# Audio tower: smoothing, two gated scan layers, routed mixture-of-experts feed-forward

A Trainium2 kernel in raw Bass, and a series of changes to it. Each change is traced through the code, then its result is given.

The kernel handles two batch rows per pair; each pair runs `SLOTS` = 36 feed-forward slots, three tiles of `M` = 12 blocks. While pair i is in its feed-forward slots, the `CHAIN` table interleaves the last steps of pair i and the early steps (smoothing, scans, normalisation, routing) of pair i+1. A prologue walks `CHAIN` for pair 0 together with `PREPARE`, which loads, transposes, folds and splits the weights. PE writes chain products into two alternating `ch_ps` banks, ACT and the Vector engine evacuate and transform them, GpSimd computes low parts and statistics, and SP moves data, including the routing weights staged through `comb_dram` into the four-slot ring `cb`. Counting semaphores, whose targets `nth` computes per pair, order all engines.

## The inputs

The reference program's inputs, by name, type and shape:

~~~text
x: float32 [16, 128, 750]
L0_tok_W: float32 [256, 128]
L0_tok_b: float32 [256]
L0_attn_Wd: float32 [2, 256, 64]
L0_attn_bd: float32 [2, 64]
L0_attn_Wi: float32 [2, 256, 64]
L0_attn_bi: float32 [2, 64]
L0_attn_A_log: float32 [2, 64]
L0_attn_Wo: float32 [2, 64, 256]
L0_attn_bo: float32 [2, 256]
L0_attn_Ws: float32 [2, 64, 256]
L0_attn_bs: float32 [2, 256]
L0_attn_gamma: float32 [256]
L0_attn_beta: float32 [256]
L0_ffn_router_w: float32 [16, 256]
L0_ffn_correction_bias: float32 [16]
L0_ffn_gate_w: float32 [16, 256, 64]
L0_ffn_up_w: float32 [16, 256, 64]
L0_ffn_down_w: float32 [16, 64, 256]
L0_ffn_shared_gate_w: float32 [512, 256]
L0_ffn_shared_up_w: float32 [512, 256]
L0_ffn_shared_down_w: float32 [256, 512]
~~~

## The kernel

This version passes the check below. Parts that the changes do not touch are left out, as marked.

~~~python
from contextlib import ExitStack
import concourse.bass as bass
from concourse import mybir
F32 = mybir.dt.float32
F32R = mybir.dt.float32r
ALU = mybir.AluOpType
ACT = mybir.ActivationFunctionType
AX = mybir.AxisListType
CHAIN = {
    0.0: [(0, "y", (1, 0))],
    0.5: [(0, "y", (1, 1))],
    1.0: [(0, "ln2_stats", 1)],
    1.5: [(1, "ewma", 0)],
    2.0: [(0, "ln2_norm", 1)],
    2.5: [(1, "ewma", 1)],
    3.0: [(0, "x2t", (1, 0))],
    3.5: [(0, "x2t", (1, 1)), (1, "tok", 0)],
    4.0: [(0, "logit", 1), (1, "tok", 1)],
    4.5: [(0, "logit_t", 1), (1, "ln1_stats", 0)],
    5.0: [(1, "tok", 2)],
    5.5: [(1, "tok", 3), (0, "route_scores", 1)],
    6.5: [(1, "spread", 0), (0, "route_groups", 1)],
# ... lines 23 to 60 left out
    30.0: [(1, "x2t", (0, 1))],
    30.5: [(1, "logit", 0)],
    31.0: [(1, "logit_t", 0)],
    32.0: [(1, "route_scores", 0)],
    33.0: [(1, "route_groups", 0)],
    34.0: [(1, "route_pick", 0)],
    35.0: [(1, "route_weights", 0)],
    35.5: [(1, "comb_store", 0)],
}
PREPARE = {
    0.0: [("tokw", 0)],
    3.5: [("tokw", 1)],
    4.0: [("tokw", 2), ("routed", 0)],
    4.5: [("softplus", 0)],
    5.0: [("routed", 1)],
    6.5: [("fold", 1)],
    8.0: [("fold", 2), ("fold", 3), ("fold", 4), ("routed", 2)],
    9.0: [("shared", 0)],
    9.5: [("shared", 1)],
    10.0: [("routed", 3)],
    11.0: [("shared", 2)],
    12.0: [("shared", 3)],
    13.5: [("routed", 4)],
    14.0: [("shared", 4)],
    15.0: [("shared", 5)],
    17.0: [("routed", 5)],
    26.5: [("staged", 0)],
}
def audio_tower_kernel(nc, x, tok_w, tok_b, wd, bd, wi, bi, a_log, wo, bo, ws, bs, router_w, corr_bias,
                       gate_w, up_w, down_w, sh_gate_w, sh_up_w, sh_down_w, out):
    B, C, T = x.shape
    D = tok_w.shape[0]
    N = wd.shape[2]
    E, _, H = gate_w.shape
    HS = sh_gate_w.shape[0]
    P = 128
    NP = B // 2
    TT = 500
    NT = 2 * T // TT
    TP = 125
    SUB = TT // TP
    NJ = NT * SUB
    KD = D // P
    MS = HS // P
    MR = E * H // P
    M = MS + MR
    NG, EG = 4, E // 4
    SLOTS = NT * M
    ALPHA = 0.1
    EPS = 1e-5
    BIG = 3e38
    RING = 4
    LAG = 2
    W_IN, W_FOLD = 6 + 1, 4 + 2 + 4 + 4 + 1
    assert C == P and D == 2 * P and 2 * N == P and 2 * H == P and 2 * T == NT * TT and M == 12
    with ExitStack() as ctx:
        def sb(name, shape, dt=F32):
            return ctx.enter_context(nc.sbuf_tensor(name, shape, dt))
        def ps(name, shape):
            return ctx.enter_context(nc.psum_tensor(name, shape, F32))
        def sem(name):
            return ctx.enter_context(nc.semaphore(name))
# ... lines 123 to 130 left out
        ends10 = sb("ends10", [P, 2, 2])
        xn2 = sb("xn2", [TP, SUB, D])
        rb = sb("rb", [P, 2, TT])
        x_hi = sb("x_hi", [P, NT, KD, TT], F32R)
        x_lo = sb("x_lo", [P, NT, KD, TT], F32R)
        zt = sb("zt", [P, T])
        ut = sb("ut", [P, T])
        t1 = sb("t1", [P, T])
        t2 = sb("t2", [P, T])
        states = sb("states", [P, 2, T], F32R)
        blocks = sb("blocks", [P, 4, TT])
        sg, hid = blocks[:, 0:2, :], blocks[:, 2:4, :]
        hid_hi = sb("hid_hi", [P, 3, TT], F32R)
        hid_lo = sb("hid_lo", [P, 3, TT], F32R)
        cb = sb("cb", [P, RING, TT])
        rstd_dram = nc.dram_tensor("rstd_scratch", (NT, TT), F32, kind="Internal").ap()
        comb_dram = nc.dram_tensor("comb_scratch", (NT, E, TT), F32, kind="Internal").ap()
        ident = sb("ident", [P, P])
        tokwT = sb("tokwT", [P, D])
# ... lines 150 to 160 left out
        LO = 2 * E
# ... lines 162 to 208 left out
        CH = E * H
# ... lines 210 to 220 left out
        u_ps = ps("u_ps", [P, 2, 512])
        ch_ps = ps("ch_ps", [P, 2, 512])
        d_ps = ps("d_ps", [P, SUB, D])
        fold_ps = [g_ps[:, 0, :], g_ps[:, 1, :], u_ps[:, 0, :], u_ps[:, 1, :],
                   d_ps[:, 0:2, :].rearrange("p j d -> p (j d)")]
        shared_ps = fold_ps + [d_ps[:, 2:4, :].rearrange("p j d -> p (j d)")]
        S = {name: sem(name) for name in (
            "x_in0", "x_in1", "zeroed", "zeroed_rw", "ones_done", "w_tok", "w_pre", "w_in", "w_fold", "w_routed0", "w_routed1", "w_routed2", "w_shared0",
            "w_shared1", "ident_done", "const_done", "fold_mm", "fold_ev", "wo_hi_done", "g_hi_done", "rw_hi_done", "spa", "spa_dve",
            "routed_hi", "routed_lo", "shared_mm", "shared_hi", "shared_lo",
            "ends_done", "scan_done", "ew_done", "tok_mm", "tok_ev", "st1", "aggr1", "rstd1", "rstd_st", "rb0", "rb1",
            "pre_mm", "z_ev", "u_ev", "abs_done", "relu_done", "exp_done", "ln_done",
            "delta_done", "decay_done", "drive_done", "ssm_done", "st_hi", "st_lo", "carry_mm", "carry_ev",
            "row_mm", "row_ev", "res_done", "y_mm", "y_ev", "st2", "aggr2", "rstd2", "xn2", "x2t_mm",
            "xhi_done", "xlo_done", "logit_mm", "logit_ev", "logt_mm", "logit_half", "logit_sum", "score_exp", "route", "comb_tr",
            "comb_st", "cb0", "cb1", "cb2", "cb3", "gate_mm", "up_mm", "down_mm", "silu_done", "t_done",
            "hid_done", "hi_done", "lo_done", "fin_done", "out0", "out1", "out2")}
        OUT = [S["out0"], S["out1"], S["out2"]]
        def nth(pair, per_pair, n):
            return pair * per_pair + n
        def wait(eng, name, value):
            if not (isinstance(value, int) and value <= 0):
                eng.wait_ge(S[name], value)
        def inc(ins, name):
            return ins.then_inc(S[name], 1)
        ZU = [1, 3, 4]
        ROUTE = {"scores": 0, "groups": 10, "pick": 18, "weights": 26}
        NROUTE = 30
        NAGGR = 7
        def reads_of(step, arg, pair):
# ... lines 251 to 261 left out
            if step == "x2t":
                return [("xlo_done", nth(pair, 6, 2 * arg[0] + arg[1] + 1))]
            if step == "logit":
                return [("logit_ev", nth(pair, 3, arg + 1))]
            if step == "logit_t":
                return [("logit_sum", nth(pair, 3, arg + 1))]
            return None
        PE_STEPS = ("tok", "pre", "carry", "class_row", "y", "x2t", "logit", "logit_t")
        in_order = [(which, step, arg) for at in sorted(CHAIN) for which, step, arg in CHAIN[at] if step in PE_STEPS]
        bank_of = {(step, arg): n % 2 for n, (_, step, arg) in enumerate(in_order)}
        last_in = [None, None]
        def ch(step, arg):
            return ch_ps[:, bank_of[step, arg], :]
        def banks_at_loop(pair):
            for which, step, arg in in_order:
                last_in[bank_of[step, arg]] = (step, arg, pair + which - 1)
        def chain_at(at, pair, have_next, have_this=True):
            for which, step, arg in CHAIN.get(at, ()):
                if which == 1 and have_next:
                    yield step, arg, pair + 1
                if which == 0 and have_this:
                    yield step, arg, pair
        def shared_part(n):
            if n < 2 * KD:
                pair_ = ((gate_hi, gate_lo), (up_hi, up_lo))[n // KD]
                return [w[:, n % KD, 0:HS].rearrange("p (m c) -> p m c", m=MS) for w in pair_]
            return [w[:, 0:MS, (n % KD) * P:(n % KD + 1) * P] for w in (down_hi, down_lo)]
        def shared_view(n):
            return shared_ps[n].rearrange("p (m c) -> p m c", m=MS)
        def pieces(s):
            got = []
            for b in range(2):
                lo, hi = max(s * TT, b * T), min((s + 1) * TT, (b + 1) * T)
                if lo < hi:
                    got.append((b, lo - b * T, hi - lo, lo - s * TT))
            return got
        def cols(j):
            return j // (NJ // 2), (j % (NJ // 2)) * TP
# ... lines 300 to 303 left out
        def _(sp):
# ... lines 305 to 321 left out
            def routed_chunk(n):
# ... lines 323 to 329 left out
                else:
                    m0 = (n - 2 * KD) * MR // 2
                    rows_ = down_w.rearrange("e h d -> (e h) d").rearrange("(m p) d -> p m d", p=P)
                    sp.dma_start(chunk[n % NT].rearrange("p (m d) -> p m d", d=D),
                                 rows_[:, m0:m0 + MR // 2, :]).then_inc(sm, 16)
            for n in range(NT):
                routed_chunk(n)
            for n, w in enumerate((sh_gate_w, sh_up_w)):
                sp.dma_start(sh_raw[n].rearrange("p (m c) -> p m c", m=MS),
                             w.rearrange("(m p) c -> p m c", p=P)).then_inc(S[f"w_shared{n}"], 16)
            def prepare(what, n):
                if what == "routed" and 1 <= n < NT:
                    routed_chunk(n - 1 + NT)
                    if n == NT - 1:
                        routed_chunk(n + NT)
                elif what == "shared" and n == KD:
                    sp.wait_ge(S["shared_mm"], KD)
                    sp.dma_start(sh_raw[2].rearrange("p (k n) -> p k n", k=KD),
                                 sh_down_w.rearrange("(k p) n -> p k n", p=P)).then_inc(S["w_shared0"], 16)
            def load_x(pair):
                wait(sp, "ew_done", nth(pair - 1, 2, 2))
                for b in range(2):
                    sp.dma_start(x_in[:, b, :], x_v[pair][:, b, :]).then_inc(S[f"x_in{b}"], 16)
            def store(pair, t):
                wait(sp, "fin_done", nth(pair, 2 * NT, 2 * t + 2))
                sp.dma_start(out_v[pair, t], h2[:, t * SUB:(t + 1) * SUB, :]).then_inc(OUT[t], 16)
            def spread(s, pair):
                wait(sp, "rstd1", nth(pair, NT, s + 1))
                sp.dma_start(rstd_dram[s].rearrange("(j p) -> p j", p=TP), rstd[0][:],
                             allow_slow_non_contiguous=True).then_inc(S["rstd_st"], 16)
                wait(sp, "rstd_st", nth(pair, 16 * NT, 16 * (s + 1)))
                sp.dma_start(rb[:, s % 2, :], rstd_dram[s].partition_broadcast(P)).then_inc(S[f"rb{s % 2}"], 16)
            def store_comb(t, pair):
                wait(sp, "comb_tr", nth(pair, NT, t + 1))
                for q in range(4):
                    n = min(32, TP - 32 * q)
                    sp.dma_start(comb_dram[t].rearrange("e (j p) -> e j p", p=TP)[:, :, 32 * q:32 * q + n],
                                 wT[32 * q:32 * q + E, :, 0:n]).then_inc(S["comb_st"], 16)
            def chain(step, arg, pair):
                if step == "comb_store":
                    store_comb(arg, pair)
                elif step == "spread":
                    spread(arg, pair)
            def load_comb(pair, t, m):
                if m == 0:
                    wait(sp, "comb_st", nth(pair, 64 * NT, 64 * (t + 1)))
                else:
                    wait(sp, "t_done", nth(pair, NT * MR, t * MR + m - RING + 1))
                for a in range(2):
                    sp.dma_start(cb[a * H:(a + 1) * H, m % RING, :],
                                 comb_dram[t, 2 * m + a].partition_broadcast(H)).then_inc(S[f"cb{m % RING}"], 16)
            def iteration(pair, have_next, first=False):
                if have_next:
                    load_x(pair + 1)
                for idx in range(SLOTS):
                    t, m = divmod(idx, M)
                    if m < MR:
                        load_comb(pair, t, m)
                    if m == 2 and idx > M:
                        store(pair, t - 1)
                    elif m == 2 and not first:
                        store(pair - 1, NT - 1)
                    for half in (0.0, 0.5):
                        for step, arg, of in chain_at(idx + half, pair, have_next):
                            chain(step, arg, of)
            for at in sorted({*CHAIN, *PREPARE}):
                for what, n in PREPARE.get(at, ()):
                    prepare(what, n)
                for step, arg, of in chain_at(at, -1, True, have_this=False):
                    chain(step, arg, of)
            iteration(0, True, first=True)
            with sp.Fori(1, NP - 1) as i:
                iteration(i, True)
            iteration(NP - 1, False)
            store(NP - 1, NT - 1)
            for t in range(NT):
                sp.wait_ge(OUT[t], 16 * NP)
        @block.gpsimd
        def _(pool):
            pool.memset(ident[:], 0.0).then_inc(S["ident_done"], 1)
            pool.wait_ge(S["ident_done"], 1)
            pool.affine_select(out=ident[:], in_=ident[:], compare_op=ALU.not_equal, fill=1.0, base=0,
                               pattern=[[-1, P]], channel_multiplier=1).then_inc(S["ident_done"], 1)
            def prepare(what, n):
                if what == "routed":
                    hi_p, lo_p = routed_parts[n]
                    pool.wait_ge(S["routed_hi"], n + 1)
                    inc(pool.tensor_tensor(lo_p, chunk[n % NT], hi_p.bitcast(F32), ALU.subtract), "routed_lo")
            def chain(step, arg, pair):
                if step == "ewma":
                    wait(pool, "scan_done", nth(pair, 4, 2 * arg + 2))
                    inc(pool.tensor_tensor(ew[:, arg, :], ew[:, arg, :], x_in[:, arg, :], ALU.add), "ew_done")
                elif step in ("ln1_stats", "ln2_stats"):
                    n = int(step[2]) - 1
                    wait(pool, f"aggr{n + 1}", nth(pair, NT * NAGGR, NAGGR * (arg + 1)))
                    if n == 0:
                        wait(pool, "rstd_st", nth(pair, 16 * NT, 16 * arg))
                    else:
                        wait(pool, "xn2", nth(pair, 3, arg))
                    inc(pool.tensor_tensor(rstd[n][:], mv[n][:, :, 1], mhalf[:], ALU.pow), f"rstd{n + 1}")
                elif step == "residual":
                    wait(pool, "row_ev", nth(pair, 1, 1))
                    hv = h_tok[:, 2 * arg:2 * arg + 2, :]
                    row = rows[:, arg // 3, :].unsqueeze(1).broadcast_to([TP, 2, D])
                    inc(pool.tensor_tensor(hv, hv, row, ALU.add), "res_done")
            def ffn(pair, idx):
                wait(pool, "hi_done", nth(pair, SLOTS, idx + 1))
                wait(pool, "down_mm", nth(pair, SLOTS, idx - 2))
                inc(pool.tensor_tensor(hid_lo[:, idx % 3, :], hid[:, idx % 2, :],
                                       hid_hi[:, idx % 3, :].bitcast(F32), ALU.subtract), "lo_done")
            def iteration(pair, have_next):
                for idx in range(SLOTS):
                    for half in (0.0, 0.5):
                        for step, arg, of in chain_at(idx + half, pair, have_next):
                            chain(step, arg, of)
                    ffn(pair, idx)
            inc(pool.memset(rw[:].bitcast(F32), 0.0), "zeroed_rw")
            pool.wait_ge(S["const_done"], 2)
            for at in sorted({*CHAIN, *PREPARE}):
                for what, n in PREPARE.get(at, ()):
# ... lines 450 to 457 left out
        def _(act):
            act.dma_start(tokb_bc[:], tok_b.partition_broadcast(TP)).then_inc(S["w_tok"], 16)
            act.dma_start(tokb_col[:, :].unsqueeze(2), tok_b.rearrange("(k p a) -> p k a", p=P, a=1),
                          allow_slow_non_contiguous=True).then_inc(S["w_pre"], 16)
            for half in (vecs[0:N, :], vecs[N:P, :]):
                for n, a in enumerate((bd, bi, a_log)):
                    act.dma_start(half[:, 2 * n:2 * n + 2], a.rearrange("l n -> n l"),
                                  allow_slow_non_contiguous=True).then_inc(S["w_in"], 16)
            act.dma_start(corr_bc[:], corr_bias.partition_broadcast(TP)).then_inc(S["w_in"], 16)
            for n, (a, dst) in enumerate(((bo, brow[:]), (bs, rows[:, 0, :]))):
                act.dma_start(bcol[:, :, n:n + 1], a[0].rearrange("(k p a) -> p k a", p=P, a=1),
                              allow_slow_non_contiguous=True).then_inc(S["w_fold"], 16)
                act.dma_start(dst, a[1].partition_broadcast(TP)).then_inc(S["w_fold"], 16)
            act.dma_start(rraw, router_w[:, :]).then_inc(S["w_fold"], 16)
            def prepare(what, n):
                if what == "softplus":
                    act.wait_ge(S["w_in"], 16 * W_IN)
                    inc(act.activation(spt[:, 0:2], vecs[:, 4:6], ACT.Abs), "spa")
                    act.wait_ge(S["spa"], 1)
                    inc(act.activation(spt[:, 2:4], spt[:, 0:2], ACT.Exp, scale=-1.0), "spa")
                    act.wait_ge(S["spa"], 2)
                    inc(act.activation(spt[:, 0:2], spt[:, 2:4], ACT.Ln, bias=1.0), "spa")
                elif what == "routed":
                    act.wait_ge(S[f"w_routed{n % NT}"], 16 * (n // NT + 1))
                    inc(act.activation(routed_parts[n][0], chunk[n % NT], ACT.Copy), "routed_hi")
                elif what == "shared":
                    act.wait_ge(S["shared_mm"], n + 1)
                    inc(act.activation(shared_part(n)[0], shared_view(n), ACT.Copy), "shared_hi")
            def chain(step, arg, pair):
                if step == "pre" and arg[0] == 1:
                    s = arg[1]
                    wait(act, "pre_mm", nth(pair, 6, 3 + s + 1))
                    wait(act, "ssm_done", nth(pair, 2, 1))
                    for b, c0, n, at in pieces(s):
                        inc(act.activation(zt[b * N:(b + 1) * N, c0:c0 + n], ch(step, arg)[0:N, at:at + n],
                                           ACT.Copy), "z_ev")
                elif step == "split":
                    layer, b = arg
                    own = slice(b * N, (b + 1) * N)
                    wait(act, "ssm_done", nth(pair, 2, layer + 1))
                    if layer == 0:
                        wait(act, "y_mm", nth(pair - 1, 6, 6))
                    else:
                        wait(act, "pre_mm", nth(pair, 6, 6))
                    inc(act.activation(states[own, b, :], t1[own, :], ACT.Copy), "st_hi")
                elif step == "ssm_log":
                    bz = vecs[:, 0:1] if arg == 0 else bias1s[:, 0:1]
                    wait(act, "z_ev", nth(pair, 8, 4 * arg + 4))
                    if arg == 0:
                        wait(act, "row_mm", nth(pair - 1, 1, 1))
                        wait(act, "st_lo", nth(pair - 1, 4, 4))
                    else:
                        wait(act, "st_lo", nth(pair, 4, 2))
                        wait(act, "carry_ev", nth(pair, 1, 1))
                    inc(act.activation(t1[:], zt[:], ACT.Abs, bias=bz), "abs_done")
                    wait(act, "abs_done", nth(pair, 2, arg + 1))
                    inc(act.activation(t1[:], t1[:], ACT.Exp, scale=-1.0), "exp_done")
                    wait(act, "exp_done", nth(pair, 2, arg + 1))
                    inc(act.activation(t1[:], t1[:], ACT.Ln, bias=1.0), "ln_done")
                elif step == "ssm_decay":
                    wait(act, "delta_done", nth(pair, 2, arg + 1))
                    inc(act.activation(zt[:], t2[:], ACT.Exp, scale=nspa[:, arg:arg + 1]), "decay_done")
                elif step == "x2t":
                    t, k = arg
                    wait(act, "x2t_mm", nth(pair, 6, 2 * t + k + 1))
                    if k == 0:
                        wait(act, "up_mm", nth(pair - 1, SLOTS, M * (t + 1)))
                    inc(act.activation(x_hi[:, t, k, :], ch(step, arg)[:, 0:TT], ACT.Copy), "xhi_done")
                elif step == "logit":
                    wait(act, "logit_mm", nth(pair, 3, arg + 1))
                    wait(act, "logt_mm", nth(pair, 3, arg))
                    inc(act.activation(logT[0:LO + E, :], ch(step, arg)[0:LO + E, 0:TT], ACT.Copy), "logit_ev")
                elif step == "logit_t":
                    wait(act, "logit_sum", nth(pair, 3, arg + 1))
                    inc(act.activation(sc[:], sc[:], ACT.Exp, scale=-1.0), "score_exp")
            def ffn(pair, idx):
                wait(act, "gate_mm", nth(pair, SLOTS, idx + 1))
                wait(act, "hid_done", nth(pair, SLOTS, idx - 1))
                inc(act.activation(sg[:, idx % 2, :], g_ps[:, idx % 2, 0:TT], ACT.Silu), "silu_done")
            def ffn_hi(pair, idx):
                wait(act, "hid_done", nth(pair, SLOTS, idx + 1))
                wait(act, "down_mm", nth(pair, SLOTS, idx - 2))
                inc(act.activation(hid_hi[:, idx % 3, :], hid[:, idx % 2, :], ACT.Copy), "hi_done")
            def iteration(pair, have_next):
                for idx in range(SLOTS):
                    for step, arg, of in chain_at(idx + 0.0, pair, have_next):
                        chain(step, arg, of)
                    ffn(pair, idx)
                    for step, arg, of in chain_at(idx + 0.5, pair, have_next):
                        chain(step, arg, of)
                    ffn_hi(pair, idx)
# ... lines 549 to 558 left out
        def _(dve):
# ... lines 560 to 566 left out
            dve.wait_ge(S["const_done"], 2)
            def prepare(what, n):
                lo_, hi_ = slice(0, N), slice(N, P)
                if what == "tokw" and n == 0:
# ... lines 571 to 634 left out
                elif what == "staged":
                    dve.wait_ge(S["routed_lo"], 2 * NT)
            def routed(ins, pair, tile, n):
                inc(ins, "route")
                wait(dve, "route", nth(pair, 3 * NROUTE, NROUTE * tile + n))
            def chain(step, arg, pair):
                if step == "ewma":
                    b = arg
                    wait(dve, f"x_in{b}", nth(pair, 16, 16))
                    inc(dve.tensor_scalar(ends10[:, b, :], x_in[:, b, 0:T:T - 1], 1.0 / ALPHA, None, ALU.mult),
                        "ends_done")
                    wait(dve, "ends_done", nth(pair, 2, b + 1))
                    wait(dve, "tok_mm", nth(pair - 1, 6, 3 * (b + 1)))
                    wait(dve, "pre_mm", nth(pair - 1, 6, 3))
                    decay = c09[:, 0:1].broadcast_to([P, T])
                    inc(dve.tensor_tensor_scan(ew[:, b, :], decay, x_in[:, b, :], ends10[:, b, 0:1],
                                               ALU.mult, ALU.add), "scan_done")
                    wait(dve, "scan_done", nth(pair, 4, 2 * b + 1))
                    inc(dve.tensor_tensor_scan(x_in[:, b, T - 1::-1], decay, x_in[:, b, T - 1::-1],
                                               ends10[:, b, 1:2], ALU.mult, ALU.add), "scan_done")
                elif step == "tok":
                    wait(dve, "tok_mm", nth(pair, 6, arg + 1))
                    wait(dve, "y_ev", nth(pair - 1, 6, arg + 1))
                    hv = h_tok[:, 2 * arg:2 * arg + 2, :]
                    inc(dve.tensor_tensor(hv, ch(step, arg)[0:TP, :].rearrange("p (j d) -> p j d", d=D),
                                          tokb_bc[:, :].unsqueeze(1).broadcast_to([TP, 2, D]), ALU.add), "tok_ev")
                    wait(dve, "tok_ev", nth(pair, 6, arg + 1))
                    if arg % 2 == 0:
                        wait(dve, "aggr1", nth(pair, NT * NAGGR, NAGGR * (arg // 2)))
                    for j in range(2):
                        inc(dve.bn_stats(stats[0][:, (2 * arg + j) % SUB, :], hv[:, j, :]), "st1")
                elif step in ("ln1_stats", "ln2_stats"):
                    n = int(step[2]) - 1
                    wait(dve, f"st{n + 1}", nth(pair, NJ, SUB * (arg + 1)))
                    wait(dve, "rstd1" if n == 0 else "xn2", nth(pair, 3, arg))
                    st, sq, a = stats[n], halves[n], f"aggr{n + 1}"
                    v0 = NAGGR * arg
# ... lines 672 to 680 left out
                elif step == "ln2_norm":
                    wait(dve, "rstd2", nth(pair, 3, arg + 1))
                    wait(dve, "x2t_mm", nth(pair, 6, 2 * arg))
                    for j in range(SUB):
                        last = dve.tensor_scalar(xn2[:, j, :], h2[:, arg * SUB + j, :], mv[1][:, j, 0:1],
                                                 rstd[1][:, j:j + 1], ALU.subtract, ALU.mult)
                    inc(last, "xn2")
                elif step == "pre":
                    layer, s = arg
                    wait(dve, "pre_mm", nth(pair, 6, 3 * layer + s + 1))
                    wait(dve, "ssm_done", nth(pair, 2, layer))
                    if layer == 0:
                        wait(dve, f"rb{s % 2}", nth(pair, 16 * (2 - s % 2), 16 * (s // 2 + 1)))
                    for b, c0, n, at in pieces(s):
                        for dst, src, name in ((zt, slice(0, N), "z_ev"), (ut, slice(N, P), "u_ev")):
                            out_, in_ = dst[b * N:(b + 1) * N, c0:c0 + n], ch(step, arg)[src, at:at + n]
                            if layer == 0:
                                inc(dve.scalar_tensor_tensor(out_, in_, cb0[src, :], rb[src, s % 2, at:at + n],
                                                             ALU.add, ALU.mult), name)
                            elif name == "u_ev":
                                inc(dve.tensor_copy(out_, in_), name)
                elif step == "ssm_log":
# ... lines 703 to 707 left out
                elif step == "ssm_decay":
                    wait(dve, "ln_done", nth(pair, 2, arg + 1))
                    wait(dve, "relu_done", nth(pair, 2, arg + 1))
                    inc(dve.tensor_tensor(t2[:], t1[:], t2[:], ALU.add), "delta_done")
                    bu = vecs[:, 2:3] if arg == 0 else bias1s[:, 1:2]
                    wait(dve, "delta_done", nth(pair, 2, arg + 1))
                    wait(dve, "u_ev", nth(pair, 8, 4 * arg + 4))
                    inc(dve.scalar_tensor_tensor(ut[:], ut[:], bu, t2[:], ALU.add, ALU.mult), "drive_done")
                elif step == "ssm_scan":
                    wait(dve, "decay_done", nth(pair, 2, arg + 1))
                    wait(dve, "drive_done", nth(pair, 2, arg + 1))
                    inc(dve.tensor_tensor_scan(t1[:], zt[:], ut[:], 0.0,
                                               ALU.mult, ALU.add), "ssm_done")
                elif step == "split":
                    layer, b = arg
                    own, other = slice(b * N, (b + 1) * N), slice((1 - b) * N, (2 - b) * N)
                    wait(dve, "st_hi", nth(pair, 4, 2 * layer + b + 1))
                    inc(dve.tensor_tensor(states[other, b, :], t1[own, :], states[own, b, :].bitcast(F32), ALU.subtract),
                        "st_lo")
                elif step == "carry":
                    wait(dve, "carry_mm", nth(pair, 1, 1))
                    inc(dve.tensor_tensor(bias1s[:], ch(step, arg)[:, 0:2], bias1[:], ALU.add), "carry_ev")
                elif step == "class_row":
                    wait(dve, "row_mm", nth(pair, 1, 1))
                    wait(dve, "res_done", nth(pair - 1, 6, 6))
                    inc(dve.tensor_tensor(rows[:], ch(step, arg)[0:TP, :].rearrange("p (b d) -> p b d", b=2),
                                          brow[:, :].unsqueeze(1).broadcast_to([TP, 2, D]), ALU.add), "row_ev")
                elif step == "y":
# ... lines 736 to 831 left out
            def ffn(pair, idx):
                t, m = divmod(idx, M)
                if m >= MS:
                    r = m - MS
                    wait(dve, f"cb{r % RING}", nth(pair, 32 * NT * MR // RING,
                                                   32 * ((t * MR + r) // RING + 1)))
                    wait(dve, "silu_done", nth(pair, SLOTS, idx + 1))
                    inc(dve.tensor_tensor(sg[:, idx % 2, :], sg[:, idx % 2, :], cb[:, r % RING, :], ALU.mult), "t_done")
                    wait(dve, "t_done", nth(pair, NT * MR, t * MR + m - MS + 1))
                else:
                    wait(dve, "silu_done", nth(pair, SLOTS, idx + 1))
# ... lines 843 to 846 left out
            def finish(pair, t):
                wait(dve, "down_mm", nth(pair, SLOTS, M * (t + 1)))
                for q in range(2):
                    hv = h2[:, t * SUB + 2 * q:t * SUB + 2 * q + 2, :]
                    inc(dve.tensor_tensor(hv, d_ps[0:TP, 2 * q:2 * q + 2, :], hv, ALU.add), "fin_done")
            def iteration(pair, have_next, first=False):
                for idx in range(SLOTS):
                    for half in (0.0, 0.5):
                        for step, arg, of in chain_at(idx + half, pair, have_next):
                            chain(step, arg, of)
                    ffn(pair, idx)
                    if idx % M == 1 and idx > M:
                        finish(pair, idx // M - 1)
                    elif idx == 1 and not first:
                        finish(pair - 1, NT - 1)
# ... lines 862 to 872 left out
        def _(pe):
            pe.wait_ge(S["ident_done"], 2)
            def prepare(what, n):
                if what == "tokw":
                    bank = fold_ps[n]
                    if n == 0:
                        pe.wait_ge(S["w_tok"], 32)
                        for k in range(KD):
                            last = pe.transpose(bank[:, k * P:(k + 1) * P], wraw[:, k, :], ident[:])
                    elif n == 1:
                        pe.wait_ge(S["w_pre"], 48)
                        pe.wait_ge(S["ones_done"], 1)
                        for k in range(KD):
                            last = pe.matmul(bank[:, 0:P], ones, wdi0[:, k, :], start=(k == 0), stop=(k == KD - 1))
                    else:
                        pe.wait_ge(S["fold_ev"], 2)
                        for k in range(KD):
                            pe.matmul(bank[:, 0:P], wraw[:, k, :], wdi0[:, k, :], start=(k == 0), stop=(k == KD - 1))
                        for k in range(KD):
                            last = pe.matmul(bank[:, P:P + 1], wdi0[:, k, :], tokb_col[:, k:k + 1],
                                             start=(k == 0), stop=(k == KD - 1))
                    inc(last, "fold_mm")
                elif what == "fold":
                    bank = fold_ps[n]
                    if n == 1:
                        pe.wait_ge(S["w_fold"], 16 * W_FOLD)
                        pe.wait_ge(S["fold_ev"], 4)
                        for o in range(2):
                            for k in range(KD):
                                last = pe.transpose(bank[:, (2 * o + k) * P:(2 * o + k + 1) * P],
                                                    wos[:, o, k * P:(k + 1) * P], ident[:])
                    elif n == 2:
                        pe.wait_ge(S["fold_ev"], 5)
                        for o in range(2):
                            for k in range(KD):
                                last = pe.matmul(bank[:, o * P:(o + 1) * P], wosT[:, o, k, :], wdi1[:, k, :],
                                                 start=(k == 0), stop=(k == KD - 1))
                    elif n == 3:
                        pe.wait_ge(S["fold_ev"], 6)
                        for k in range(KD):
                            last = pe.matmul(bank[:, 0:1], wdi1[:, k, :], bsum[:, k:k + 1],
                                             start=(k == 0), stop=(k == KD - 1))
                    else:
                        for k in range(KD):
                            last = pe.transpose(bank[:, k * E:(k + 1) * E], rraw[:, k * P:(k + 1) * P],
                                                ident[0:E, 0:E])
                    inc(last, "fold_mm")
                elif what == "shared":
                    pe.wait_ge(S["fold_ev"], 11)
                    pe.wait_ge(S[f"w_shared{n // KD % 2}"], 16 * (n // (2 * KD) + 1))
                    raw, k = sh_raw[n // KD], n % KD
                    for m in range(MS):
                        a = (raw.rearrange("p (m c) -> p m c", m=MS)[:, m, k * P:(k + 1) * P] if n < 2 * KD
                             else raw.rearrange("p (k n) -> p k n", k=KD)[:, k, m * P:(m + 1) * P])
                        last = pe.transpose(shared_ps[n][:, m * P:(m + 1) * P], a, ident[:])
                    inc(last, "shared_mm")
            def chain(step, arg, pair):
# ... lines 930 to 936 left out
                if step == "tok":
                    if arg % 3 == 0:
                        wait(pe, "ew_done", nth(pair, 2, arg // 3 + 1))
                    for n in range(2):
                        b, c0 = cols(2 * arg + n)
# ... lines 942 to 951 left out
                elif step == "pre":
                    layer, s = arg
                    if layer == 0:
                        wait(pe, "ew_done", nth(pair, 2, 1 if s == 0 else 2))
                    else:
                        wait(pe, "st_lo", nth(pair, 4, 1 if s == 0 else 2))
                    for b, c0, n, at in pieces(s):
                        if layer == 0:
                            last = pe.matmul(ch_ps[:, at:at + n], f0[:], ew[:, b, c0:c0 + n], start=True, stop=True)
                        else:
                            for w in (g_hi, g_lo):
                                last = pe.matmul(ch_ps[:, at:at + n], w[:], states[:, b, c0:c0 + n],
                                                 start=(w is g_hi), stop=(w is g_lo))
                    inc(last, "pre_mm")
                elif step == "carry":
                    wait(pe, "ssm_done", nth(pair, 2, 1))
                    for s in range(2):
                        last = pe.matmul(ch_ps[:, s:s + 1], sbd[:, s, :], t1[:, T - 1:T], start=True, stop=True)
                    inc(last, "carry_mm")
                elif step == "class_row":
                    wait(pe, "ssm_done", nth(pair, 2, 2))
                    for b in range(2):
                        last = pe.matmul(ch_ps[0:TP, b * D:(b + 1) * D],
                                         t1[:, T - 1:T].broadcast_to([P, TP]), ws1[:, b, :],
                                         start=True, stop=True)
                    inc(last, "row_mm")
                elif step == "y":
                    t, q = arg
                    wait(pe, "st_lo", nth(pair, 4, 3 if t == 0 else 4))
                    for n in range(2):
                        b, c0 = cols(t * SUB + 2 * q + n)
                        for w in (wo_hi, wo_lo):
                            last = pe.matmul(ch_ps[0:TP, n * D:(n + 1) * D], states[:, b, c0:c0 + TP], w[:],
                                             start=(w is wo_hi), stop=(w is wo_lo))
                    inc(last, "y_mm")
                elif step == "logit":
                    wait(pe, "xlo_done", nth(pair, 6, 2 * arg + 2))
                    parts = ((x_hi, 0, LO + E), (x_lo, 0, E), (x_lo, 1, E), (x_hi, 1, LO + E))
                    for n, (xx, k, e1) in enumerate(parts):
                        last = pe.matmul(ch_ps[0:e1, 0:TT], rw[:, k, 0:e1], xx[:, arg, k, :], start=(n == 0),
                                         stop=(n == len(parts) - 1), skip_group_check=True)
                    inc(last, "logit_mm")
                elif step == "logit_t":
                    wait(pe, "logit_ev", nth(pair, 3, arg + 1))
                    for j in range(SUB):
                        last = pe.transpose(ch_ps[0:TP, j * P:(j + 1) * P], logT[:, j * TP:(j + 1) * TP], ident[:])
                    inc(last, "logt_mm")
            def down(pair, idx):
# ... lines 1000 to 1011 left out
            def ffn(pair, idx, before):
                t, m = divmod(idx, M)
                def product(bank, hi_w, lo_w):
                    ms = slice(m * P, (m + 1) * P)
                    for k in range(KD):
                        for n, (w, xx) in enumerate(((hi_w, x_hi), (hi_w, x_lo), (lo_w, x_hi))):
                            last = pe.matmul(bank, w[:, k, ms], xx[:, t, k, :], start=(k == 0 and n == 0),
                                             stop=(k == KD - 1 and n == 2))
                    return last
# ... lines 1021 to 1027 left out
                inc(product(u_ps[:, idx % 2, 0:TT], up_hi, up_lo), "up_mm")
            def iteration(pair, have_next, first=False):
                for idx in range(SLOTS):
                    for step, arg, of in chain_at(idx + 0.0, pair, have_next):
                        chain(step, arg, of)
                    ffn(pair, idx, list(chain_at(idx + 0.5, pair, have_next)))
                    if idx >= LAG:
                        down(pair, idx - LAG)
                    elif not first:
                        down(pair - 1, SLOTS + idx - LAG)
# ... lines 1038 to 1050 left out
_INS = ["x", "L0_tok_W", "L0_tok_b", "L0_attn_Wd", "L0_attn_bd", "L0_attn_Wi", "L0_attn_bi", "L0_attn_A_log",
# ... lines 1052 to 1054 left out
def kernel(**inputs):
# ... lines 1056 to 1061 left out
    for name in _INS:
        a = _np.ascontiguousarray(inputs[name])
        arrays[f"in_{name}_dram"] = a
        args.append(nc.dram_tensor(f"in_{name}_dram", a.shape, _mybir.dt.from_np(a.dtype), kind="ExternalInput").ap())
    shape = (inputs["x"].shape[0], inputs["x"].shape[2], inputs["L0_tok_W"].shape[0])
    args.append(nc.dram_tensor("out_0_dram", shape, _mybir.dt.float32, kind="ExternalOutput").ap())
# ... lines 1068 to 1071 left out
~~~

## The check

Each version is built for the chip and then run in the instruction-level simulator with its race detector on. The run must end, and the outputs must be finite and agree with the reference within bounds. A version can fail by a data race (a PSUM bank conflict among them), a semaphore race, a deadlock, NaN or inf, wrong values, a read of memory that it has not written, or a refusal by the build. The simulator fills memory that was never written with NaN and refuses most reads of bytes that still belong to an earlier tile.

## Change 1, to the kernel above

~~~diff
--- before.py
+++ after.py
@@ -70,21 +70,29 @@
 PREPARE = {
     0.0: [("tokw", 0)],
     3.5: [("tokw", 1)],
-    4.0: [("tokw", 2), ("routed", 0)],
-    4.5: [("softplus", 0)],
-    5.0: [("routed", 1)],
-    6.5: [("fold", 1)],
-    8.0: [("fold", 2), ("fold", 3), ("fold", 4), ("routed", 2)],
-    9.0: [("shared", 0)],
-    9.5: [("shared", 1)],
-    10.0: [("routed", 3)],
-    11.0: [("shared", 2)],
-    12.0: [("shared", 3)],
-    13.5: [("routed", 4)],
-    14.0: [("shared", 4)],
-    15.0: [("shared", 5)],
-    17.0: [("routed", 5)],
+    4.0: [("tokw", 2)],
+    11.0: [("routed", 0)],
+    12.0: [("softplus", 0)],
+    13.5: [("routed", 1)],
+    14.5: [("fold", 1)],
+    14.6: [("fold", 2)],
+    15.5: [("fold", 3), ("fold", 4), ("routed", 2), ("shared", 0)],
+    16.5: [("shared", 1)],
+    17.5: [("shared", 2), ("routed", 3)],
+    20.2: [("shared", 3)],
+    21.7: [("routed", 4)],
+    22.5: [("shared", 4)],
+    23.0: [("shared", 5)],
+    24.0: [("routed", 5)],
     26.5: [("staged", 0)],
+}
+DEFERRED = {
+    0.0: [("logit", 0)],
+    0.5: [("logit_t", 0)],
+    1.0: [("route_scores", 0)],
+    1.5: [("route_groups", 0)],
+    2.0: [("route_pick", 0)],
+    2.5: [("route_weights", 0), ("comb_store", 0)],
 }
 def audio_tower_kernel(nc, x, tok_w, tok_b, wd, bd, wi, bi, a_log, wo, bo, ws, bs, router_w, corr_bias,
                        gate_w, up_w, down_w, sh_gate_w, sh_up_w, sh_down_w, out):
@@ -275,8 +283,14 @@
         def banks_at_loop(pair):
             for which, step, arg in in_order:
                 last_in[bank_of[step, arg]] = (step, arg, pair + which - 1)
+        deferred = [s for at in DEFERRED for s in DEFERRED[at]]
         def chain_at(at, pair, have_next, have_this=True):
+            if isinstance(pair, int) and pair == 0:
+                for step, arg in DEFERRED.get(at, ()):
+                    yield step, arg, 0
             for which, step, arg in CHAIN.get(at, ()):
+                if not have_this and (step, arg) in deferred:
+                    continue
                 if which == 1 and have_next:
                     yield step, arg, pair + 1
                 if which == 0 and have_this:
~~~

The change moves most weight-preparation steps later in the prologue and moves the first tile's routing steps for pair 0, from `logit` to `comb_store`, into the first iteration. Two things are to be checked: whether SP issues `store_comb(0, 0)` before it reaches a wait that needs its `comb_st` increments, and whether each `ch_ps` bank is evacuated before the moved `logit` and `logit_t` write it.

In `iteration(0, True, first=True)` SP calls `load_comb` for a slot with `m < MR` before it walks that slot's `chain_at`. At slot 0, `load_comb(0, 0, 0)` waits for `comb_st` at 64. Those 64 are the four DMAs of 16 in `store_comb(0, 0)`. The prologue now skips `("comb_store", 0)`, because `have_this` is false and the step is in `deferred`; it is yielded at 2.5, in SP's slot 2. SP waits at slot 0, with `comb_st` at 0, for DMAs that stand two slots later in its own stream.

The Vector engine needs no `cb` in slots 0 to 3: `shared_view` cuts 512 columns into `MS` blocks of 128, so `MS` is 4. At slot 4, `r` is 0 and `ffn` waits for `cb0` at 32, the two DMAs behind SP's wait. ACT's `ffn_hi` for slot 4 then waits for a fifth `hid_done`, and the feed-forward stops.

At the banks, `logit` waits for `xlo_done` at 2, and `logit_t` for `logit_ev` at 1, which follows it. Tile 0's `x2t` results have left `ch_ps` by then. The machine stops at the first place.

Verdict: it deadlocks.

Result: the version deadlocked.

~~~text
DeadlockException: Deadlock detected!
simulate(): machine quiescent with 40 timeline(s) still parked — deadlock:
  core 0 I-1210: parked on SemWait { wait: SyncWait { sync_type: semaphore, id: 184, ant_name: Some("hid_done"), wait_mode: sem_ge_imm, wait_value: Some(5), wait_reg: None }, receive_overhead_ns: 4 }
  core 0 I-2533: parked on SemWait { wait: SyncWait { sync_type: semaphore, id: 175, ant_name: Some("cb0"), wait_mode: sem_ge_imm, wait_value: Some(32), wait_reg: None }, receive_overhead_ns: 11 }
  core 0 I-5023: parked on DeviceAcquire { device: Engine { engine: PE, component: WAIT_STAGE }, role: OTHER, parts: DeviceParts { mask: 65535, mode: 0 } }
[cut]
~~~

## Change 2, to the kernel above

This one passes the check and is taken as given; a later change starts from it.

~~~diff
--- before.py
+++ after.py
@@ -70,21 +70,29 @@
 PREPARE = {
     0.0: [("tokw", 0)],
     3.5: [("tokw", 1)],
-    4.0: [("tokw", 2), ("routed", 0)],
-    4.5: [("softplus", 0)],
-    5.0: [("routed", 1)],
-    6.5: [("fold", 1)],
-    8.0: [("fold", 2), ("fold", 3), ("fold", 4), ("routed", 2)],
-    9.0: [("shared", 0)],
-    9.5: [("shared", 1)],
-    10.0: [("routed", 3)],
-    11.0: [("shared", 2)],
-    12.0: [("shared", 3)],
-    13.5: [("routed", 4)],
-    14.0: [("shared", 4)],
-    15.0: [("shared", 5)],
-    17.0: [("routed", 5)],
+    4.0: [("tokw", 2)],
+    11.0: [("routed", 0)],
+    12.0: [("softplus", 0)],
+    13.5: [("routed", 1)],
+    14.5: [("fold", 1)],
+    14.6: [("fold", 2)],
+    15.5: [("fold", 3), ("fold", 4), ("routed", 2), ("shared", 0)],
+    16.5: [("shared", 1)],
+    17.5: [("shared", 2), ("routed", 3)],
+    20.2: [("shared", 3)],
+    21.7: [("routed", 4)],
+    22.5: [("shared", 4)],
+    23.0: [("shared", 5)],
+    24.0: [("routed", 5)],
     26.5: [("staged", 0)],
+}
+DEFERRED = {
+    0.0: [("logit", 0)],
+    0.5: [("logit_t", 0)],
+    1.0: [("route_scores", 0)],
+    1.5: [("route_groups", 0)],
+    2.0: [("route_pick", 0)],
+    2.5: [("route_weights", 0), ("comb_store", 0)],
 }
 def audio_tower_kernel(nc, x, tok_w, tok_b, wd, bd, wi, bi, a_log, wo, bo, ws, bs, router_w, corr_bias,
                        gate_w, up_w, down_w, sh_gate_w, sh_up_w, sh_down_w, out):
~~~

## Change 3, to the kernel above

~~~diff
--- before.py
+++ after.py
@@ -137,7 +137,7 @@
         ut = sb("ut", [P, T])
         t1 = sb("t1", [P, T])
         t2 = sb("t2", [P, T])
-        states = sb("states", [P, 2, T], F32R)
+        st = sb("st", [P, 2, T], F32R)
         blocks = sb("blocks", [P, 4, TT])
         sg, hid = blocks[:, 0:2, :], blocks[:, 2:4, :]
         hid_hi = sb("hid_hi", [P, 3, TT], F32R)
@@ -228,7 +228,7 @@
             "x_in0", "x_in1", "zeroed", "zeroed_rw", "ones_done", "w_tok", "w_pre", "w_in", "w_fold", "w_routed0", "w_routed1", "w_routed2", "w_shared0",
             "w_shared1", "ident_done", "const_done", "fold_mm", "fold_ev", "wo_hi_done", "g_hi_done", "rw_hi_done", "spa", "spa_dve",
             "routed_hi", "routed_lo", "shared_mm", "shared_hi", "shared_lo",
-            "ends_done", "scan_done", "ew_done", "tok_mm", "tok_ev", "st1", "aggr1", "rstd1", "rstd_st", "rb0", "rb1",
+            "ends_done", "scan_done", "ew_done", "tok_mm", "tok_ev", "st1", "aggr1", "rstd1", "rstd_st", "rb",
             "pre_mm", "z_ev", "u_ev", "abs_done", "relu_done", "exp_done", "ln_done",
             "delta_done", "decay_done", "drive_done", "ssm_done", "st_hi", "st_lo", "carry_mm", "carry_ev",
             "row_mm", "row_ev", "res_done", "y_mm", "y_ev", "st2", "aggr2", "rstd2", "xn2", "x2t_mm",
@@ -358,7 +358,7 @@
                 sp.dma_start(rstd_dram[s].rearrange("(j p) -> p j", p=TP), rstd[0][:],
                              allow_slow_non_contiguous=True).then_inc(S["rstd_st"], 16)
                 wait(sp, "rstd_st", nth(pair, 16 * NT, 16 * (s + 1)))
-                sp.dma_start(rb[:, s % 2, :], rstd_dram[s].partition_broadcast(P)).then_inc(S[f"rb{s % 2}"], 16)
+                sp.dma_start(rb[:, s % 2, :], rstd_dram[s].partition_broadcast(P)).then_inc(S["rb"], 16)
             def store_comb(t, pair):
                 wait(sp, "comb_tr", nth(pair, NT, t + 1))
                 for q in range(4):
@@ -427,6 +427,12 @@
                     else:
                         wait(pool, "xn2", nth(pair, 3, arg))
                     inc(pool.tensor_tensor(rstd[n][:], mv[n][:, :, 1], mhalf[:], ALU.pow), f"rstd{n + 1}")
+                elif step == "split":
+                    layer, b = arg
+                    own, other = slice(b * N, (b + 1) * N), slice((1 - b) * N, (2 - b) * N)
+                    wait(pool, "st_hi", nth(pair, 4, 2 * layer + b + 1))
+                    inc(pool.tensor_tensor(st[other, b, :], t1[own, :], st[own, b, :].bitcast(F32), ALU.subtract),
+                        "st_lo")
                 elif step == "residual":
                     wait(pool, "row_ev", nth(pair, 1, 1))
                     hv = h_tok[:, 2 * arg:2 * arg + 2, :]
@@ -499,7 +505,7 @@
                         wait(act, "y_mm", nth(pair - 1, 6, 6))
                     else:
                         wait(act, "pre_mm", nth(pair, 6, 6))
-                    inc(act.activation(states[own, b, :], t1[own, :], ACT.Copy), "st_hi")
+                    inc(act.activation(st[own, b, :], t1[own, :], ACT.Copy), "st_hi")
                 elif step == "ssm_log":
                     bz = vecs[:, 0:1] if arg == 0 else bias1s[:, 0:1]
                     wait(act, "z_ev", nth(pair, 8, 4 * arg + 4))
@@ -690,7 +696,7 @@
                     wait(dve, "pre_mm", nth(pair, 6, 3 * layer + s + 1))
                     wait(dve, "ssm_done", nth(pair, 2, layer))
                     if layer == 0:
-                        wait(dve, f"rb{s % 2}", nth(pair, 16 * (2 - s % 2), 16 * (s // 2 + 1)))
+                        wait(dve, "rb", nth(pair, 16 * NT, 16 * (s + 1)))
                     for b, c0, n, at in pieces(s):
                         for dst, src, name in ((zt, slice(0, N), "z_ev"), (ut, slice(N, P), "u_ev")):
                             out_, in_ = dst[b * N:(b + 1) * N, c0:c0 + n], ch(step, arg)[src, at:at + n]
@@ -718,12 +724,6 @@
                     wait(dve, "drive_done", nth(pair, 2, arg + 1))
                     inc(dve.tensor_tensor_scan(t1[:], zt[:], ut[:], 0.0,
                                                ALU.mult, ALU.add), "ssm_done")
-                elif step == "split":
-                    layer, b = arg
-                    own, other = slice(b * N, (b + 1) * N), slice((1 - b) * N, (2 - b) * N)
-                    wait(dve, "st_hi", nth(pair, 4, 2 * layer + b + 1))
-                    inc(dve.tensor_tensor(states[other, b, :], t1[own, :], states[own, b, :].bitcast(F32), ALU.subtract),
-                        "st_lo")
                 elif step == "carry":
                     wait(dve, "carry_mm", nth(pair, 1, 1))
                     inc(dve.tensor_tensor(bias1s[:], ch(step, arg)[:, 0:2], bias1[:], ALU.add), "carry_ev")
@@ -960,7 +960,7 @@
                             last = pe.matmul(ch_ps[:, at:at + n], f0[:], ew[:, b, c0:c0 + n], start=True, stop=True)
                         else:
                             for w in (g_hi, g_lo):
-                                last = pe.matmul(ch_ps[:, at:at + n], w[:], states[:, b, c0:c0 + n],
+                                last = pe.matmul(ch_ps[:, at:at + n], w[:], st[:, b, c0:c0 + n],
                                                  start=(w is g_hi), stop=(w is g_lo))
                     inc(last, "pre_mm")
                 elif step == "carry":
@@ -981,7 +981,7 @@
                     for n in range(2):
                         b, c0 = cols(t * SUB + 2 * q + n)
                         for w in (wo_hi, wo_lo):
-                            last = pe.matmul(ch_ps[0:TP, n * D:(n + 1) * D], states[:, b, c0:c0 + TP], w[:],
+                            last = pe.matmul(ch_ps[0:TP, n * D:(n + 1) * D], st[:, b, c0:c0 + TP], w[:],
                                              start=(w is wo_hi), stop=(w is wo_lo))
                     inc(last, "y_mm")
                 elif step == "logit":
~~~

The change renames `states` to `st`, replaces `rb0` and `rb1` with one semaphore `rb`, and moves the `split` subtraction from the Vector engine to GpSimd. Two things are to be checked: whether `rb` reaching `16 * (s + 1)` proves that the broadcast into `rb[:, s % 2, :]` has landed, and whether the GpSimd `split` is ordered against every other access of `t1` and `st`.

`spread(0, 0)` issues a broadcast into `rb[:, 0, :]` that adds 16 to `rb`; `spread(1, 0)` issues one into `rb[:, 1, :]` that adds 16 to the same semaphore. Before the second, SP waits for `rstd1` at 2 and `rstd_st` at 32. These count GpSimd's `pow` results and SP's own stores of `rstd[0]`; neither counts the first broadcast or its reader. `rb` has two slots, which the kernel counted apart with `rb0` and `rb1`, and no printed wait holds the second broadcast behind the first one's reader, so both can be in flight.

The Vector engine's `pre` for `s` = 0 waits for `rb` at 16. The Trainium skill's page "DMA: Bandwidth & Descriptors" states that each engine of a DMA adds its own 1, and that two DMAs sharing a semaphore can fill the count together. Fifteen from the first and one from the second make 16 while part of `rb[:, 0, :]` is stale. The wait does not identify its broadcast: a semaphore race, harmful on a chip too.

GpSimd's `split` waits for `st_hi`, which ACT raises after `ssm_done`. ACT's next write of `t1` and PE's reads of `st` wait for `st_lo`, so that place is ordered. The race on `rb` remains.

Verdict: it fails with a semaphore race.

Result: the version failed with a semaphore race.

~~~text
SemaphoreRace: SP (I-86) increments semaphore 137:rb from 16 to 32 and is not ordered after DVE (I-2280)'s wait for it >= 16, which can be met by SP (I-78) (incremented it to 16) and also by this update: on hardware the wait may pass after either.
~~~

## Change 4, on top of change 2

~~~diff
--- before.py
+++ after.py
@@ -283,8 +283,14 @@
         def banks_at_loop(pair):
             for which, step, arg in in_order:
                 last_in[bank_of[step, arg]] = (step, arg, pair + which - 1)
+        deferred = [s for at in DEFERRED for s in DEFERRED[at]]
         def chain_at(at, pair, have_next, have_this=True):
+            if isinstance(pair, int) and pair == 0:
+                for step, arg in DEFERRED.get(at, ()):
+                    yield step, arg, 0
             for which, step, arg in CHAIN.get(at, ()):
+                if not have_this and (step, arg) in deferred:
+                    continue
                 if which == 1 and have_next:
                     yield step, arg, pair + 1
                 if which == 0 and have_this:
@@ -391,7 +397,10 @@
                     load_x(pair + 1)
                 for idx in range(SLOTS):
                     t, m = divmod(idx, M)
-                    if m < MR:
+                    if first and idx == RING:
+                        for ahead in range(RING):
+                            load_comb(pair, t, ahead)
+                    if m < MR and not (first and idx < RING):
                         load_comb(pair, t, m)
                     if m == 2 and idx > M:
                         store(pair, t - 1)
~~~

The change moves pair 0's first-tile routing steps from the prologue into the first iteration and has SP issue that iteration's first `RING` `load_comb` calls together at slot `RING`. Two things are to be checked: whether `last_in` and the `ch_ps` bank waits hold for `logit` and `logit_t` in their new position, and whether those `cb` loads follow `store_comb(0, 0)` and precede every wait that needs them.

`bank_of` alternates over `in_order`, built from the unchanged `CHAIN`. The per-pair counts (tok 6, pre 6, carry 1, class_row 1, y 6, x2t 6, logit 3, logit_t 3) give 32 steps. `logit` 0 and `logit_t` 0 are numbers 30 and 31, in banks 0 and 1; `y` (1, 0) and (1, 1) are 0 and 1, in the same banks. PE now runs `logit`, `y` (1, 0), `logit_t`, `y` (1, 1). `last_in` has one entry per bank, and within each bank the sequence is unchanged, so each predecessor is too. `logit_t` waits for `logit_ev`, which follows `xlo_done` at 2, the count `reads_of` gives for `x2t` (0, 1).

SP skips `load_comb` in slots 0 to 3 and issues `store_comb(0, 0)` at 2.5. At slot 4, `load_comb(0, 0, 0)` finds its 64 on `comb_st` coming from that store; the next three have `t_done` targets of -2, -1 and 0, which `wait` drops. `load_comb(0, 0, 4)` then needs `t_done` at 1. The Vector engine's slots 0 to 3 are below `MS` = 4 and take the branch that waits for `silu_done` and for no `cb`; slot 4 waits for `cb0` at 32, already issued, and raises `t_done`.

Verdict: it passes the check.

Result: the version passed the check.

## Change 5, to the kernel above

~~~diff
--- before.py
+++ after.py
@@ -365,11 +365,6 @@
                     n = min(32, TP - 32 * q)
                     sp.dma_start(comb_dram[t].rearrange("e (j p) -> e j p", p=TP)[:, :, 32 * q:32 * q + n],
                                  wT[32 * q:32 * q + E, :, 0:n]).then_inc(S["comb_st"], 16)
-            def chain(step, arg, pair):
-                if step == "comb_store":
-                    store_comb(arg, pair)
-                elif step == "spread":
-                    spread(arg, pair)
             def load_comb(pair, t, m):
                 if m == 0:
                     wait(sp, "comb_st", nth(pair, 64 * NT, 64 * (t + 1)))
@@ -391,12 +386,13 @@
                         store(pair - 1, NT - 1)
                     for half in (0.0, 0.5):
                         for step, arg, of in chain_at(idx + half, pair, have_next):
-                            chain(step, arg, of)
-            for at in sorted({*CHAIN, *PREPARE}):
-                for what, n in PREPARE.get(at, ()):
-                    prepare(what, n)
-                for step, arg, of in chain_at(at, -1, True, have_this=False):
-                    chain(step, arg, of)
+                            if step == "comb_store":
+                                store_comb(arg, of)
+                            elif step == "spread":
+                                spread(arg, of)
+            for s in range(NT):
+                spread(s, 0)
+            store_comb(0, 0)
             iteration(0, True, first=True)
             with sp.Fori(1, NP - 1) as i:
                 iteration(i, True)
~~~

The change replaces SP's prologue walk over `CHAIN` and `PREPARE` with direct calls to `spread` and `store_comb` for pair 0, and inlines `chain` into `iteration`. Two things are to be checked: whether the direct calls keep the order and counts that `rstd_st` and `comb_st` waits expect, and whether every load that `w_routed0` to `w_routed2` and `w_shared0` are waited for is still issued.

Each `spread` stores with 16 on `rstd_st` and waits for `16 * (s + 1)`. Three calls in order give 16, 32 and 48, the per-pair 48. `store_comb(0, 0)` issues four DMAs of 16, the 64 that `load_comb` expects. Order and counts at this place are right.

The removed walk was also SP's caller of `prepare`. For `"routed"` it issued `routed_chunk(3)` at n = 1, then chunks 4 and 5 at n = 2; for `"shared"` at n = 2 it loaded `sh_down_w` with 16 on `w_shared0`. What remains is `for n in range(NT): routed_chunk(n)`, the first three chunks, and one load each for `sh_gate_w` and `sh_up_w`.

ACT's `("routed", 3)` at 10.0 waits for `w_routed0` at 32, and chunk 0 supplies 16. Its `("shared", 2)` copy at 11.0 stands behind that wait, so `shared_hi` stays at 2. PE's `("shared", 4)` waits for `w_shared0` at 32, where the gate load supplies 16. ACT's later `logit` copy is blocked too, so PE's `logit_t` lacks `logit_ev`, routing cannot finish, and `store_comb(0, 0)` cannot get `comb_tr`. The missing loads stand nowhere in SP's remaining stream: a deadlock.

Verdict: it deadlocks.

Result: the version deadlocked.

~~~text
DeadlockException: Deadlock detected!
simulate(): machine quiescent with 28 timeline(s) still parked — deadlock:
  core 0 I-1111: parked on SemWait { wait: SyncWait { sync_type: semaphore, id: 109, ant_name: Some("w_routed0"), wait_mode: sem_ge_imm, wait_value: Some(32), wait_reg: None }, receive_overhead_ns: 8 }
  core 0 I-1113: parked on DeviceAcquire { device: Engine { engine: Activation, component: WAIT_STAGE }, role: OTHER, parts: DeviceParts { mask: 65535, mode: 0 } }
  core 0 I-1115: parked on DeviceAcquire { device: Engine { engine: Activation, component: WAIT_STAGE }, role: OTHER, parts: DeviceParts { mask: 65535, mode: 0 } }
  core 0 I-1117: parked on DeviceAcquire { device: Engine { engine: Activation, component: WAIT_STAGE }, role: OTHER, parts: DeviceParts { mask: 65535, mode: 0 } }
[cut]
~~~

## Change 6, to the kernel above

~~~diff
--- before.py
+++ after.py
@@ -383,7 +383,10 @@
                     load_x(pair + 1)
                 for idx in range(SLOTS):
                     t, m = divmod(idx, M)
-                    if m < MR:
+                    if first and idx == RING:
+                        for ahead in range(RING):
+                            load_comb(pair, t, ahead)
+                    if m < MR and not (first and idx < RING):
                         load_comb(pair, t, m)
                     if m == 2 and idx > M:
                         store(pair, t - 1)
~~~

The change makes SP, in the first iteration only, hold back the first `RING` `load_comb` calls and issue them together at slot `RING`. Two things are to be checked: whether no engine needs those `cb` slots before SP can reach slot `RING`, and whether the order and counts of increments on `cb0` to `cb3` still match the waits in the Vector engine's `ffn`.

`shared_view` cuts 512 columns into `MS` blocks of 128, so `MS` is 4 and `MR` 8. In slots 0 to 3 the Vector engine's `ffn` takes the branch below `MS`, which waits for `silu_done` and for no `cb`; the first `cb` wait is slot 4, `cb0` at 32. SP reaches slot 4 through `load_x(1)`, which waits for pair 0's two `ew_done`. Slot 2 stores nothing, since `idx > M` is false and `first` is true, and `CHAIN` has no `spread` or `comb_store` from 0.0 to 3.5.

At slot 4 SP issues blocks 0 to 3 of tile 0 in ascending order. Block 0 waits for `comb_st` at 64, supplied by the prologue's `comb_store`; blocks 1 to 3 have `t_done` targets -2, -1 and 0, which `wait` drops. Block 4 then waits for `t_done` at 1, raised by the slot-4 product after `cb0` reached 32, so `cb[:, 0, :]` is overwritten only after its reader.

Each load adds two DMAs of 16. Every block is still loaded once, six times 32 per slot semaphore, the 192 in `32 * NT * MR // RING`. The waits match.

Verdict: it passes the check.

Result: the version passed the check.
